# Tensor engine: earlier read of the recount flag near the end of stage 1, and the recount moved into the fallback branch of stage 2

A Trainium2 kernel in raw Bass, reviewed for correctness before it was run.

## The reference

~~~python
import numpy as np
import jax
import jax.numpy as jnp
def _softmax(x, axis=-1):
    return jax.nn.softmax(x, axis=axis)
def _gelu(x):
    return jax.nn.gelu(x, approximate=True)
def _silu(x):
    return jax.nn.silu(x)
def _sigmoid(x):
    return jax.nn.sigmoid(x)
def _layernorm(x, axis=-1, eps=1e-05):
    m = jnp.mean(x, axis=axis, keepdims=True)
    v = jnp.var(x, axis=axis, keepdims=True)
    return (x - m) / jnp.sqrt(v + eps)
def _scatter_add(tgt, idx, src, axis=0):
    return tgt.at[idx].add(src)
def _segment_sum(src, seg, n):
    return jax.ops.segment_sum(src, seg, n)
kernel_name = 'mk_gnn_preln_d1_gnn_r8_fece94'
def setup_inputs(seed: int=0):
    np.random.seed(seed)
    _w = jnp.asarray
    def _rec_inputs():
        import jax
        import jax.numpy as jnp
        _gk = jax.random.key(seed)
        x = -6.415e-05 + 1 * jax.random.normal(jax.random.fold_in(_gk, 1), (1250, 1024), jnp.float32)
        _s = jax.random.randint(jax.random.fold_in(_gk, 2), (20000,), 0, 1250, jnp.int32)
        _d = jax.random.randint(jax.random.fold_in(_gk, 3), (20000,), 0, 1250, jnp.int32)
        _loop = jnp.arange(1250, dtype=jnp.int32)
        src = jnp.concatenate([_s, _d, _loop])
        dst = jnp.concatenate([_d, _s, _loop])
        _o = jnp.argsort(dst, stable=True)
        src = src[_o]
        dst = dst[_o]
        return (x, src, dst)
    x, src, dst = _rec_inputs()
    def _L0_gnn_setup():
        import jax, jax.numpy as jnp
        import numpy as np
        N_NODES = 1250
        N_EDGES = 10000
        D = 1024
        def _sage_sum(h, src, dst, Ws, Wn, b):
            h_neigh = jax.ops.segment_sum(h[src], dst, num_segments=N_NODES)
            return h @ Ws + h_neigh @ Wn + b
        key = jax.random.key(seed)
        ks = jax.random.split(key, 8)
        s = 1.0 / np.sqrt(D)
        x = jax.random.normal(ks[0], (N_NODES, D), dtype=jnp.float32)
        edge_index = jax.random.randint(ks[1], (2, N_EDGES), 0, N_NODES, dtype=jnp.int32)
        Ws1 = jax.random.normal(ks[2], (D, D), dtype=jnp.float32) * s
        Wn1 = jax.random.normal(ks[3], (D, D), dtype=jnp.float32) * s
        b1 = jnp.zeros((D,), dtype=jnp.float32)
        Ws2 = jax.random.normal(ks[4], (D, D), dtype=jnp.float32) * s
        Wn2 = jax.random.normal(ks[5], (D, D), dtype=jnp.float32) * s
        b2 = jnp.zeros((D,), dtype=jnp.float32)
        return {'x': x, 'edge_index': edge_index, 'Ws1': Ws1, 'Wn1': Wn1, 'b1': b1, 'Ws2': Ws2, 'Wn2': Wn2, 'b2': b2}
    _L0_gnn_all = _L0_gnn_setup()
    _L0_gnn_in = {k: v for k, v in _L0_gnn_all.items() if k in ('Ws1', 'Wn1', 'b1', 'Ws2', 'Wn2', 'b2')}
    del _L0_gnn_all
    return {'x': x, 'src': src, 'dst': dst, 'L0_gnn_Ws1': _L0_gnn_in['Ws1'], 'L0_gnn_Wn1': _L0_gnn_in['Wn1'], 'L0_gnn_b1': _L0_gnn_in['b1'], 'L0_gnn_Ws2': _L0_gnn_in['Ws2'], 'L0_gnn_Wn2': _L0_gnn_in['Wn2'], 'L0_gnn_b2': _L0_gnn_in['b2']}
def reference(x, src, dst, L0_gnn_Ws1, L0_gnn_Wn1, L0_gnn_b1, L0_gnn_Ws2, L0_gnn_Wn2, L0_gnn_b2):
    import jax
    import jax.numpy as jnp
    def _L0_gnn_ref(x, edge_index, Ws1, Wn1, b1, Ws2, Wn2, b2):
        import jax, jax.numpy as jnp
        import numpy as np
        N_NODES = 1250
        N_EDGES = 10000
        D = 1024
        def _sage_sum(h, src, dst, Ws, Wn, b):
            h_neigh = jax.ops.segment_sum(h[src], dst, num_segments=N_NODES)
            return h @ Ws + h_neigh @ Wn + b
        src, dst = (edge_index[0], edge_index[1])
        h = _sage_sum(x, src, dst, Ws1, Wn1, b1)
        h = _sage_sum(h, src, dst, Ws2, Wn2, b2)
        return h
    edge_index = jnp.stack([src, dst])
    h = jnp.maximum(_layernorm(x, axis=-1), 0.0)
    x = x + _L0_gnn_ref(h, edge_index, L0_gnn_Ws1, L0_gnn_Wn1, L0_gnn_b1, L0_gnn_Ws2, L0_gnn_Wn2, L0_gnn_b2)
    return x
_drawn_inputs = setup_inputs
def setup_inputs(seed=0):
    import zlib
    import numpy as np
    out = dict(_drawn_inputs(seed))
    spreads = {'L0_gnn_b1': (0.0, 0.8), 'L0_gnn_b2': (0.0, 0.8)}
    factors = {}
    for name, (base, spread) in spreads.items():
        noise = np.random.default_rng([zlib.crc32(name.encode()), seed]).standard_normal(out[name].shape)
        drawn = base * np.exp(spread * noise) if base else spread * noise
        out[name] = jnp.asarray(drawn.astype(out[name].dtype))
    for name, factor in factors.items():
        out[name] = (out[name] * factor).astype(out[name].dtype)
    return out
~~~

## The kernel before

This version passed the check below.

Parts that the change does not touch are left out, as marked.

~~~python
import concourse.bass as bass
from concourse import mybir
from contextlib import ExitStack
F32 = mybir.dt.float32
F32R = mybir.dt.float32r
F16 = mybir.dt.float16
I32 = mybir.dt.int32
ALU = mybir.AluOpType
ACT = mybir.ActivationFunctionType
P = 128
N = 1250
D = 1024
E = 41250
KF = D // P
NT = -(-N // P)
LAST = N - (NT - 1) * P
NPAD = NT * P
HALF = D // 2
HI, LO = 0, 1
PRODUCTS = ((HI, HI), (HI, LO), (LO, HI))
CH = ((0, 416), (416, 416), (832, 418))
WIN = 16
NW = NPAD // WIN
WPT = P // WIN
ROW = 5
ROWX = 16
EROWS = E // ROW
SAMPLE = 3
EP = 125
EPP = E // EP
RPP = EPP // ROW
NSAMP = RPP // SAMPLE
KEY = WIN + 2
ANY = 8
NCOL = NT * WIN
GROUP = 3
NG = -(-NW // GROUP)
HOT = 4
NS = NW // 2
SPW = WPT // 2
SLAB_LAG = 6
EPS = 1e-5
EARLY = 8
LEAD, SPAN = 0, 80
LO_LAG = 8
HOT_AHEAD = 3
KB = KF // 2
MB = NT // 2
ROWS2 = MB * P
LEFT = {1: ((0, 0), (1, 1), ALU.add), 2: ((1, 0), (1, 1), ALU.add), 3: ((0, 0),), 4: ((1, 1),),
        5: ((0, 0), (0, 1), ALU.add), 6: ((1, 0), (0, 0), ALU.subtract), 7: ((0, 1), (1, 1), ALU.subtract)}
RIGHT = {1: ((0, 0), (1, 1), ALU.add), 2: ((0, 0),), 3: ((0, 1), (1, 1), ALU.subtract), 4: ((1, 0), (0, 0), ALU.subtract),
         5: ((1, 1),), 6: ((0, 0), (0, 1), ALU.add), 7: ((1, 0), (1, 1), ALU.add)}
TARGETS = {1: ((0, 0, ALU.add), (1, 1, ALU.add)), 2: ((1, 0, ALU.add), (1, 1, ALU.subtract)),
           3: ((0, 1, ALU.add), (1, 1, ALU.add)), 4: ((0, 0, ALU.add), (1, 0, ALU.add)),
           5: ((0, 0, ALU.subtract), (0, 1, ALU.add)), 6: ((1, 1, ALU.add),), 7: ((0, 0, ALU.add),)}
SEQUENCE = (("s", 3), ("s", 6), ("y", 7), ("s", 7), ("y", 4), ("s", 4), ("y", 1), ("s", 1), ("y", 5), ("s", 5),
            ("y", 2), ("s", 2), ("y", 3), ("y", 6))
STEPS = len(SEQUENCE) * KB
PARTIALS = len(SEQUENCE) * MB
BANKS2 = (6, 7, 0, 1, 2, 3, 4, 5)
PREP = 5
QUARTERS = ((0, 0), (1, 1), (0, 1), (1, 0))
SUMS = (1, 3, 6, 4, 7)
BATCHES = tuple((what, k) for what in ("s", "y") for k in range(KB))
NSUMS = len(BATCHES) * len(SUMS)
PARTS = 2 * (KF - 1) - 1
LOAD_AT = 2
def new_left(p):
    return p == 0 or SEQUENCE[p - 1][1] != SEQUENCE[p][1]
def left_number(p, k):
    return sum(new_left(q) for q in range(p)) * KB - (not new_left(p)) * KB + k
def left_is_sum(p):
    return len(LEFT[SEQUENCE[p][1]]) == 3
def right_is_sum(p):
    return len(RIGHT[SEQUENCE[p][1]]) == 3
def left_sums(p):
    return sum(KB for q in range(p + 1) if new_left(q) and left_is_sum(q))
def right_sums(n):
    return sum(right_is_sum(q // KB) for q in range(n))
def sum_of(n):
    what, m = SEQUENCE[n // KB]
    return BATCHES.index((what, n % KB)) * len(SUMS) + SUMS.index(m)
def prepared(part):
    return [i for i in range(NSUMS) if 1 + i * PARTS // NSUMS == part]
def evictions():
    seen = set()
    for p, (what, m) in enumerate(SEQUENCE):
        blocks = [(what, row, col) for row, col, _ in TARGETS[m]]
        for i in range(MB):
            for row, col, op in TARGETS[m]:
                yield p, i, row, col, op, "ACT" if what == "y" and (what, row, col) not in seen else "DVE"
        seen.update(blocks)
def evicted(engine, g):
    return sum(e[5] == engine and e[0] * MB + e[1] <= g for e in evictions())
def writes_of(what, row, col, i):
    seen, found = {"ACT": 0, "DVE": 0}, []
    for p, j, r, c, _, engine in evictions():
        seen[engine] += 1
        if (SEQUENCE[p][0], r, c, j) == (what, row, col, i):
            found.append((p, engine, seen[engine]))
    return found
def up(size):
    return -(-size // 32) * 32
def rows_of(t):
    return LAST if t == NT - 1 else P
def group_of(w):
    return w // GROUP
def last_of_group(w):
    return w % GROUP == GROUP - 1 or w == NW - 1
def slab_sequence():
    for i in (*range(EARLY, NT - 2), (NT - 2, NT - 1), (NT, NT + 1), *range(NT + 2, 2 * NT - 2)):
        tiles = i if isinstance(i, tuple) else (i,)
        yield from (("y1", tile, k) for k in range(KF) for tile in tiles)
    a, b = 2 * NT - 2, 2 * NT - 1
    yield from (("y1", i, k) for i in (a, b) for k in (5, 6))
    yield from (("y1", i, k) for i in (a, b) for k in (7, 0, 1, 2, 3, 4))
def first_slab(i):
    return 5 if i >= 2 * NT - 2 else 0
def last_slab(i):
    return 4 if i >= 2 * NT - 2 else KF - 1
def stage1_order():
    order, w = [], 0
    for n, slab in enumerate(slab_sequence()):
        order.append(slab)
        while w < NW and LEAD + (group_of(w) + 1) * GROUP * SPAN // NW <= n:
            order.append(("count", w))
            w += 1
    return order[:-12] + [("check",)] + order[-12:]
def y1_ends():
    events = stage1_order()
    return {max(p for p, e in enumerate(events) if e[:2] == ("y1", i)): i for i in range(EARLY, 2 * NT)}
def sync_order():
    ends = y1_ends()
    yield ("windows", EARLY - 1)
    for p, event in enumerate(stage1_order()):
        if event[:2] == ("y1", NT - 1):
            yield ("slab", event[2])
            if event[2] == 2:
                yield ("windows", EARLY)
        if event == ("y1", 2 * NT - 1, 6):
            yield ("w_st", 0)
        if p in ends and ends[p] == NT - 1:
            yield ("windows", EARLY + 1)
def scalar_order():
    ends = y1_ends()
    slabs = [p for p, event in enumerate(stage1_order()) if event[:2] == ("y1", NT - 1)]
    for p, event in enumerate(stage1_order()):
        if p in ends:
            yield ("y1", ends[p])
        if event[0] == "count" and last_of_group(event[1]):
            yield ("count", group_of(event[1]))
        if p - SLAB_LAG in slabs:
            yield ("slab", slabs.index(p - SLAB_LAG))
def vector_order():
    yield from (("hot", u) for u in range(HOT_AHEAD))
    slabs = [p for p, event in enumerate(stage1_order()) if event[:2] == ("y1", NT - 1)]
    for p, event in enumerate(stage1_order()):
        if event[0] == "count" and event[1] % 2 == 0 and event[1] // 2 + HOT_AHEAD < NS:
            yield ("hot", event[1] // 2 + HOT_AHEAD)
        if p - LO_LAG in slabs:
            yield ("slab", slabs.index(p - LO_LAG))
def gnn_kernel(nc, x, src, dst, ws1, wn1, b1, ws2, wn2, b2, out):
    edge_rows = nc.dram_tensor("edge_rows", (EROWS + P + 3, ROWX), F16, kind="Internal").ap()
    y1_dram = nc.dram_tensor("y1_dram", (N, D), F32, kind="Internal").ap()
    sums_dram = nc.dram_tensor("sums_dram", (NSUMS, P, 2, HALF), F32, kind="Internal").ap()
    ctx = ExitStack()
    with ctx:
        base = up(nc.sbuf_base)
        def at(name, shape, dt, offset):
            return nc.alloc_sbuf_tensor_at(name, shape, dt, offset=base + offset)
        def sem(name):
            return ctx.enter_context(nc.semaphore(name))
        AT0 = 2 * KF * NPAD * 4
        R0 = AT0 + NT * NPAD * 4
        W0 = R0 + 2 * HALF * 4 * NT
        HT = at("HT", [P, 2, KF, NPAD], F32R, 0)
        AT = at("AT", [P, NT, NPAD], F32R, AT0)
        xin = at("xin", [P, NT, D], F32, AT0)
        hbuf = at("hbuf", [P, 2, D], F32, AT0 + NT * D * 4)
        W = at("W", [P, KF, 2, HALF], F32R, W0)
        W_raw = at("W_raw", [P, KF, 2, HALF], F32, W0)
        o = R0
        hot_m = at("hot_m", [P, HOT, ROW, P, 2], F16, o); o += up(HOT * ROW * P * 2 * 2)
        hot_n = at("hot_n", [P, HOT, ROW, NCOL, 2], F16, o); o += up(HOT * ROW * NCOL * 2 * 2)
        HOT_END = o
        iota_m = at("iota_m", [P, P, 2], F16, o); o += up(P * 2 * 2)
        iota_n = at("iota_n", [P, NCOL, 2], F16, o); o += up(NCOL * 2 * 2)
        window_edges = at("window_edges", [P, NW, ROWX], F16, o); o += up(NW * ROWX * 2)
        pair_m = at("pair_m", [P, NS, ROW, 2], F16, o); o += up(NS * ROW * 2 * 2)
        pair_key = at("pair_key", [P, NS, ROW, 2], F16, o); o += up(NS * ROW * 2 * 2)
        win_start = at("win_start", [P, NW], F16, o); o += up(NW * 2)
        row_f = at("row_f", [1, NW], F32, o); o += up(NW * 4)
        row_i = at("row_i", [1, NW], I32, o); o += up(NW * 4)
        ident = at("ident", [P, P], F32, o); o += up(P * 4)
        edge_f16 = at("edge_f16", [EP, RPP, ROWX], F16, o); o += up(RPP * ROWX * 2)
        edge_ints = at("edge_ints", [EP, 2, EPP], I32, o); o += up(2 * EPP * 4)
        src_parts = at("src_parts", [EP, 2, EPP], I32, o); o += up(2 * EPP * 4)
        samples = at("samples", [EP, NSAMP, NW], F16, o); o += up(NSAMP * NW * 2)
        pad_row = at("pad_row", [P, ROWX], F16, o); o += up(ROWX * 2)
        assert o <= W0, o - W0
        any_cols = at("any_cols", [P, NT, P], F32, R0)
        o = R0 + NT * P * 4
        edges = at("edges", [EP, RPP, 3, ROW], F32, o); o += up(EPP * 3 * 4)
        any_m = at("any_m", [P, 2, P], F16, o); o += up(2 * P * 2)
        any_n = at("any_n", [P, 2, NT * P], F16, o); o += up(2 * NT * P * 2)
        any_iota = at("any_iota", [P, NT, P], F16, o); o += up(NT * P * 2)
        any_key = at("any_key", [EP, RPP, ROW], F32, o); o += up(EPP * 4)
        zeros = at("zeros", [P, P], F16, o); o += up(P * 2)
        assert o <= HOT_END, o - HOT_END
        o = W0 + KF * 2 * HALF * 4
        y1_out = at("y1_out", [P, 2, HALF], F32, o); o += up(2 * HALF * 4)
        C0 = o
        h1T = at("h1T", [P, KF, NPAD], F32, R0)
        ST0 = W0 + 5 * 2 * HALF * 4
        W_st = at("W_st", [P, 2, KF, P], F32R, ST0)
        W_st_raw = at("W_st_raw", [P, 2, KF, P], F32, ST0)
        y_st = at("y_st", [P, 2, NT, P], F32R, ST0 + 2 * D * 4)
        y_st_raw = at("y_st_raw", [P, 2, NT, P], F32, ST0 + 2 * D * 4)
        left = at("left", [P, KB, 2, ROWS2], F32R, W0)
        left_sum = at("left_sum", [P, KB, 2, ROWS2], F32, W0)
        prep = at("prep", [P, PREP, 2, HALF], F32R, W0)
        prep_sum = at("prep_sum", [P, PREP, 2, HALF], F32, W0)
        quarters = at("quarters", [P, len(QUARTERS), HALF], F32, ST0 + 2 * D * 4 + 2 * NPAD * 4)
# ... lines 225 to 236 left out
        degree = at("degree", [P, NG], F32, o); o += up(NG * 4)
        check = at("check", [P, 1], F32, o); o += 32
        ones = at("ones", [P, 1], F32, o); o += 32
        ones_f16 = at("ones_f16", [P, 1], F16, o); o += 32
# ... lines 241 to 243 left out
        flag_f = at("flag_f", [P, 1], F32, o); o += 32
        flag = at("flag", [1, 1], I32, o); o += 32
        assert base + o <= nc.sbuf_usable_end, (base + o, nc.sbuf_usable_end)
        PS = ctx.enter_context(nc.psum_tensor("PS", [P, 8, 512], F32))
        PSF = PS[:, :, :].rearrange("p b n -> p (b n)")
# ... lines 249 to 260 left out
        y1_done = sem("y1_done"); y1_freed = sem("y1_freed"); y1_saved = [sem(f"y1_saved_{i}") for i in range(2)]
        check_ready = sem("check_ready"); check_summed = sem("check_summed"); flag_ready = sem("flag_ready")
        g_self = sem("g_self"); g_ready = sem("g_ready"); g_free = sem("g_free"); g_counts = sem("g_counts"); g_saved = sem("g_saved"); g_written = sem("g_written")
        wst_in = sem("wst_in"); wst_hi = sem("wst_hi"); wst_lo = sem("wst_lo"); wst_used = sem("wst_used")
# ... lines 265 to 276 left out
        COUNT_BANKS = (4, 5)
        ACH = ((0, 4), (4, 4), (8, 2))
        CHBANK = ((0, 1, 2), (3, 4, 5))
        def h1_block(row, col, k):
            return h1T[:, col * KB + k, row * ROWS2:(row + 1) * ROWS2]
        def result(what, row, col, i):
            return (s2 if what == "s" else y2)[:, row * MB + i, col * HALF:(col + 1) * HALF]
        def wait_step(engine, n):
            p, k = divmod(n, KB)
            if k == KB - 1:
                engine.wait_ge(tile_done, (p + 1) * MB)
            else:
                engine.wait_ge(step_done, p * (KB - 1) + k + 1)
        block = ctx.enter_context(nc.Block())
        @block.sync
        def _(sp):
            def slab_used(k):
                if k == KF - 1:
                    sp.wait_ge(y1_done, NT)
                else:
                    sp.wait_ge(w_used, k + 1)
            def load_w(m, half, k):
# ... lines 299 to 312 left out
            for t in range(2, NT):
                load_x_tile(t)
            with nc.allow_non_contiguous_dma("4 KB bias as a column for each feature tile"):
                sp.dma_start(b1_sb[:, :], b1.rearrange("(k p) -> p k", p=P)).then_inc(consts_in, 16)
            sp.wait_ge(setup, 2)
# ... lines 318 to 321 left out
            def load_windows(a):
                _, rows = nc.values_load_multi_w_load_instructions(
                    row_i[0:1, a * WPT:(a + 1) * WPT], engines=(mybir.EngineType.SP,), min_val=0, max_val=EROWS,
                    skip_runtime_bounds_check_because="a count of sampled edges times 3, less 3 and at least 0: at most EROWS - 3")
                for j in range(WPT):
# ... lines 327 to 334 left out
            for what, n in sync_order():
                if what == "slab":
                    slab_used(n)
                    load_w(wn1, 1, n)
                elif what == "w_st":
                    sp.wait_ge(w_used, KF - 1 + 2)
                    load_w_st()
                else:
                    load_windows(n)
            sp.wait_ge(flag_ready, 1)
            redo = sp.value_load(flag[0:1, 0:1], min_val=0, max_val=1)
            with sp.If(redo != 0):
                sp.wait_ge(counts_saved, NG)
                for t in range(NT):
                    sp.wait_ge(g_saved, t + 1)
                    sp.dma_start(AT[:, :, t * P:(t + 1) * P].bitcast(F32), any_cols[:, :, :]).then_inc(g_written, 16)
            def quarter(what, row, col, k, to):
                return sp.dma_start(to, (ws2 if what == "s" else wn2)[row * HALF + k * P:row * HALF + (k + 1) * P,
                                                                      col * HALF:(col + 1) * HALF])
            def load_quarters(batch):
# ... lines 355 to 368 left out
            def load_right(n):
                if n >= KB:
                    wait_step(sp, n - KB)
                elif n == KB - 1:
                    sp.wait_ge(h1_done, KF)
                if right_is_sum(n // KB):
                    sp.dma_start(right[:, KB - 1 - n % KB, :, :].bitcast(F32), sums_dram[sum_of(n), :, :, :]).then_inc(right_in[n % KB], 16)
                else:
                    what, m = SEQUENCE[n // KB]
                    quarter(what, *RIGHT[m][0], n % KB, right_sum[:, KB - 1 - n % KB, LO, :]).then_inc(right_in[n % KB], 16)
# ... lines 379 to 404 left out
        def _(pool):
# ... lines 406 to 449 left out
            for a in range(NT):
# ... lines 451 to 453 left out
                def in_pairs(field):
                    return rows[:, :, field * ROW:(field + 1) * ROW].rearrange("p (u e) i -> p u e i", e=2)
                def pairs(tile):
                    return tile[:, a * SPW:(a + 1) * SPW, :, :].rearrange("p u i e -> p u e i")
                nc.gpsimd.tensor_copy(pairs(pair_m), in_pairs(0))
                nc.gpsimd.tensor_tensor(place, place, win_start[:, a * WPT:(a + 1) * WPT].unsqueeze(2).to_broadcast([P, WPT, ROW]),
# ... lines 460 to 492 left out
            for n in range(STEPS):
                (p, k), m = divmod(n, KB), SEQUENCE[n // KB][1]
                if new_left(p) and left_is_sum(p):
                    wait_step(pool, n - KB)
                    a, b, op = LEFT[m]
                    pool.wait_ge(h1_freed, 1 + 3 + 3 * (KB if a[1] == b[1] == 0 else KF))
                    nc.gpsimd.tensor_tensor(left_sum[:, k, LO, :], h1_block(*a, k), h1_block(*b, k), op).then_inc(left_summed, 1)
                if 3 * KB <= n < 3 * KB + NT:
                    add_bias(n - 3 * KB)
        @block.scalar
        def _(act):
# ... lines 504 to 552 left out
            def load_y_st(j):
                if j:
                    act.wait_ge(h1_done, j)
                else:
                    act.wait_ge(y1_saved[0], NT * 16)
                    act.wait_ge(y1_saved[1], NT * 16)
# ... lines 559 to 572 left out
            for what, n in scalar_order():
                if what == "slab":
                    w_high(KF + n, n)
                elif what == "count":
                    save_counts(n)
                else:
                    if n == 2 * NT - 1:
                        w_st_high(0)
                    save_y1(n)
            act.wait_ge(flag_ready, 1)
            redo = act.value_load(flag[0:1, 0:1], min_val=0, max_val=1)
            with act.If(redo != 0):
                for t in range(NT):
                    act.wait_ge(g_counts, t + 1)
# ... lines 587 to 622 left out
            def y2_split_high(half, t):
                r = rows_of(t)
                act.wait_ge(left_summed, left_sums(10 if half == 0 else len(SEQUENCE) - 1))
                act.wait_ge(dve_evicted, writes_of("y", t // MB, half, t % MB)[-1][2])
                nc.scalar.activation(y2_high[:r, 1 - half, t, :], y2[:r, t, half * HALF:(half + 1) * HALF],
# ... lines 628 to 631 left out
            for n in range(STEPS):
# ... lines 633 to 637 left out
                if new_left(p):
                    if left_is_sum(p):
                        act.wait_ge(left_summed, left_sums(p) - KB + k + 1)
                        whole = left_sum[:, k, LO, :]
                    else:
                        if n >= KB:
                            wait_step(act, n - KB)
                        act.wait_ge(h1_freed, 1 + 3 + 3 * (KF if n >= KB else KB))
                        whole = h1_block(*LEFT[m][0], k)
                    nc.scalar.activation(left[:, k, HI, :], whole, ACT.Copy).then_inc(left_hi, 1)
# ... lines 648 to 658 left out
        def _(dve):
# ... lines 660 to 685 left out
            def cast_edges():
# ... lines 687 to 690 left out
                def column(part):
                    return edge_f16[:, :, part * ROW:(part + 1) * ROW]
                nc.vector.tensor_copy(column(2), edge_ints[:, 1, :].rearrange("p (r c) -> p r c", c=ROW)).then_inc(edges_cast, 1)
                dve.wait_ge(src_split, 1)
# ... lines 695 to 735 left out
            for what, n in vector_order():
                if what == "hot":
                    one_hots(n)
                else:
                    if n == 0:
                        dve.wait_ge(w_lo, KF)
                    w_low(KF + n, n)
            dve.wait_ge(counts_saved, NG)
            nc.vector.reduce_sum(check[:, 0:1], degree[:, :], axis=mybir.AxisListType.X).then_inc(check_ready, 1)
            dve.wait_ge(check_summed, 1)
            chain(nc.vector.tensor_scalar(flag_f[0:1, 0:1], PS[0:1, 0, 0:1], float(E), None, ALU.not_equal))
            nc.vector.tensor_copy(flag[0:1, 0:1], flag_f[0:1, 0:1]).then_inc(flag_ready, 1)
            dve.wait_ge(flag_ready, 1)
            redo = dve.value_load(flag[0:1, 0:1], min_val=0, max_val=1)
            with dve.If(redo != 0):
                nc.vector.tensor_copy(edges[:, :, :, :].rearrange("p r a c -> p r (a c)"), edge_f16[:, :, 0:3 * ROW])
                for c in range(NT):
# ... lines 753 to 755 left out
                for t in range(NT):
# ... lines 757 to 764 left out
                    dve.wait_ge(g_self, NT + 3 * t + 3)
                    with dve.Fori(0, RPP // 2) as pair:
                        for q in range(2 * ROW):
                            odd, i = divmod(q, ROW)
# ... lines 769 to 788 left out
            def evict(p, tiles):
                what = SEQUENCE[p][0]
                for q, i, row, col, op, engine in evictions():
                    if q == p and i in tiles and engine == "DVE":
                        g, t = p * MB + i, row * MB + i
                        r = rows_of(t) if what == "s" else P
                        earlier = [w for w in writes_of(what, row, col, i) if w[0] < p]
                        if earlier:
                            dve.wait_ge(dve_evicted if earlier[-1][1] == "DVE" else act_evicted, earlier[-1][2])
                        else:
                            dve.wait_ge(x2_biased[col], t + 1)
                        dve.wait_ge(tile_done, g + 1)
# ... lines 801 to 805 left out
                r, c = rows_of(t), slice(half * HALF, (half + 1) * HALF)
                dve.wait_ge(y2_hi, half * NT + t + 1)
                nc.vector.tensor_tensor(y2_low[:r, t, c], y2[:r, t, c], y2_high[:r, 1 - half, t, :].bitcast(F32),
                                        ALU.subtract).then_inc(y2_lo, 1)
            for n in range(STEPS):
                (p, k), m = divmod(n, KB), SEQUENCE[n // KB][1]
                if n == KB:
                    for t in range(NT):
                        add_bias(t)
                if k == 2 and n >= KB:
                    evict(p - 1, range(2))
                if new_left(p):
                    dve.wait_ge(left_hi, left_number(p, k) + 1)
                    whole = left_sum[:, k, LO, :] if left_is_sum(p) else h1_block(*LEFT[m][0], k)
                    nc.vector.tensor_tensor(left[:, k, LO, :], whole, left[:, k, HI, :].bitcast(F32),
                                            ALU.subtract).then_inc(left_lo, 1)
                if not right_is_sum(p):
                    dve.wait_ge(right_hi, n - right_sums(n) + 1)
                    nc.vector.tensor_tensor(right[:, KB - 1 - k, LO, :], right_sum[:, KB - 1 - k, LO, :],
                                            right[:, KB - 1 - k, HI, :].bitcast(F32), ALU.subtract).then_inc(right_lo, 1)
                if k == 2 and n >= KB:
                    evict(p - 1, range(2, MB))
                if 11 * KB <= n < 11 * KB + NT:
                    y2_split_low(0, n - 11 * KB)
            evict(len(SEQUENCE) - 1, range(MB))
            for t in range(NT):
                y2_split_low(1, t)
            for half in range(2):
                for t in range(NT):
                    g, r = PARTIALS + half * NT + t, rows_of(t)
                    c = s2[:r, t, half * HALF:(half + 1) * HALF]
                    dve.wait_ge(dve_evicted, done[0])
                    dve.wait_ge(tile_done, g + 1)
                    nc.vector.tensor_tensor(c, c, PS[:r, BANKS2[g % 8], :], ALU.add).then_inc(out_ready, 1)
        @block.tensor
        def _(pe):
            def count_window(w):
                g, col, (u, e) = group_of(w), w % GROUP * NCOL, divmod(w, 2)
                pe.wait_ge(hot_ready, u + 1)
                if w % GROUP == 0 and g >= 2:
                    pe.wait_ge(counts_saved, g - 1)
                for i in range(ROW):
                    ins = nc.tensor.matmul(PS[:, COUNT_BANKS[g % 2], col:col + NCOL], hot_m[:, u % HOT, i, :, e],
                                           hot_n[:, u % HOT, i, :, e], start=i == 0, stop=i == ROW - 1)
                ins.then_inc(hot_free, 1)
            def slab_products(bank, t, k, first, last):
                r = rows_of(t)
                for m, (a, b) in enumerate(PRODUCTS):
                    ins = nc.tensor.matmul(PS[:r, bank, :], HT[:, a, k, t * P:t * P + r], W[:, k, b, :],
                                           start=first and m == 0, stop=last and m == 2)
                return ins
            def y1_products(i, k, first, last):
                (half, t), bank = divmod(i, NT), BR1 + i % Y1_BANKS
                if first:
                    pe.wait_ge(y1_freed, i + 1)
                    pe.wait_ge(ht_lo, t + 1)
                if t == 0:
                    pe.wait_ge(w_lo, half * KF + k + 1)
                ins = slab_products(bank, t, k, first, last)
                if last:
                    ins.then_inc(y1_done, 1)
                elif t == NT - 1:
                    ins.then_inc(w_used, 1)
            pe.wait_ge(setup, 6)
            def transposes(t):
                r = rows_of(t)
                pe.wait_ge(h_ready, t + 1)
                if t >= 2:
                    pe.wait_ge(ht_lo, t - 1)
                for k in range(KF):
                    c = 2 * (t % 2) * 512 + k * P
                    last = nc.tensor.transpose(PSF[:, c:c + r], hbuf[:r, t % 2, k * P:(k + 1) * P], ident[:r, :r])
                last.then_inc(h_turned, 1)
            transposes(0)
            for i in range(EARLY):
                for k in range(KF):
                    y1_products(i, k, k == 0, k == KF - 1)
                    if i == 0 and k == 1:
                        transposes(1)
                    if k == 3:
                        transposes(i + 2)
                    if i == 1 and k == 1:
                        pe.wait_ge(sampled, 1)
                        for q in range(NSAMP):
                            ins = nc.tensor.matmul(PS[0:1, 5, 0:NW], ones_f16[:EP, :], samples[:, q, :],
                                                   start=q == 0, stop=q == NSAMP - 1)
                        ins.then_inc(counted, 1)
            pe.wait_ge(ht_lo, NT)
            for what, *rest in stage1_order():
                n, step = (rest + [None])[0], rest[1:]
                if what == "y1":
                    i, k = n, step[0]
                    y1_products(i, k, k == first_slab(i), k == last_slab(i))
                elif what == "count":
                    count_window(n)
                else:
                    pe.wait_ge(check_ready, 1)
                    nc.tensor.matmul(PS[0:1, 0, 0:1], ones[:, :], check[:, :], start=True, stop=True).then_inc(check_summed, 1)
            pe.wait_ge(flag_ready, 1)
            redo = pe.value_load(flag[0:1, 0:1], min_val=0, max_val=1)
            with pe.If(redo != 0):
                for t in range(NT):
                    if t:
                        pe.wait_ge(g_saved, t)
                    pe.wait_ge(g_ready, t * EPP + 1)
                    for bank, (c, n) in enumerate(ACH):
                        nc.tensor.matmul(PS[:, bank, 0:n * P], zeros[:EP, :], any_n[:EP, 0, c * P:(c + n) * P], start=True, stop=False)
                    with pe.Fori(0, RPP // 2) as pair:
                        for q in range(2 * ROW):
                            pe.wait_ge(g_ready, pair * (2 * ROW) + (t * EPP + q + 1))
                            for bank, (c, n) in enumerate(ACH):
                                ins = nc.tensor.matmul(PS[:, bank, 0:n * P], any_m[:EP, q % 2, :],
                                                       any_n[:EP, q % 2, c * P:(c + n) * P], start=False, stop=False)
                            ins.then_inc(g_free, 1)
                    for bank, (c, n) in enumerate(ACH):
                        ins = nc.tensor.matmul(PS[:, bank, 0:n * P], zeros[:EP, :], any_iota[:EP, c:c + n, :],
                                               start=False, stop=True)
                    ins.then_inc(g_counts, 1)
                pe.wait_ge(g_written, 16 * NT)
            def feature_tile(j, parity, dt):
                banks = CHBANK[parity]
                pe.wait_ge(h1_freed, j * 3 + 1)
                pe.wait_ge(wst_lo, j + 1)
                for k in range(KF):
                    for m, (a, b) in enumerate(PRODUCTS):
                        for c, (o_, w_) in enumerate(CH):
                            ins = nc.tensor.matmul(PS[:, banks[c], 0:w_], W_st[:, a, k, :], HT[:, b, k, o_:o_ + w_],
                                                   start=k == 0 and m == 0, stop=False)
                ins.then_inc(wst_used, 1)
                pe.wait_ge(yst_lo, j * 2 + 2)
                for s in range(NT):
                    r = rows_of(s)
                    for part in (HI, LO):
                        for c, (o_, w_) in enumerate(CH):
                            ins = nc.tensor.matmul(PS[:, banks[c], 0:w_], y_st[:r, part, s, :].bitcast(dt),
                                                   AT[:r, s, o_:o_ + w_].bitcast(dt),
                                                   start=False, stop=s == NT - 1 and part == LO)
                ins.then_inc(h1_done, 1)
            def bank_free(g):
                if g < 8:
                    if g >= 2:
                        pe.wait_ge(h1_freed, 1 + 3 + 3 * (KF if BANKS2[g] > 2 else KF - 1))
                elif g - 8 < PARTIALS:
                    pe.wait_ge(act_evicted, evicted("ACT", g - 8))
                    pe.wait_ge(dve_evicted, evicted("DVE", g - 8))
                else:
                    pe.wait_ge(out_ready, g - 8 - PARTIALS + 1)
            def partial_products(p):
                for k in range(KB):
                    pe.wait_ge(left_lo, left_number(p, k) + 1)
                    if right_is_sum(p):
                        pe.wait_ge(right_in[k], 16 * (p + 1))
                    else:
                        pe.wait_ge(right_lo, p * KB + k - right_sums(p * KB) + 1)
                    for i in range(MB):
                        g = p * MB + i
                        if k == 0:
                            bank_free(g)
                        for j, (a, b) in enumerate(PRODUCTS):
                            ins = nc.tensor.matmul(PS[:, BANKS2[g % 8], :], left[:, k, a, i * P:(i + 1) * P], right[:, KB - 1 - k, b, :],
                                                   start=k == 0 and j == 0, stop=k == KB - 1 and j == 2)
                        if k == KB - 1:
                            ins.then_inc(tile_done, 1)
                    if k < KB - 1:
                        ins.then_inc(step_done, 1)
            def neighbours(half, t, dt):
                g = PARTIALS + half * NT + t
                bank_free(g)
                for s in range(NT):
                    r = rows_of(s)
                    if t == 0:
                        pe.wait_ge(y2_lo, half * NT + s + 1)
                    for part in (HI, LO):
                        y = y2_high[:r, 1 - half, s, :] if part == HI else y2_low[:r, s, half * HALF:(half + 1) * HALF]
                        ins = nc.tensor.matmul(PS[:rows_of(t), BANKS2[g % 8], :],
                                               AT[:r, s, t * P:t * P + rows_of(t)].bitcast(dt), y.bitcast(dt),
                                               start=s == 0 and part == HI, stop=s == NT - 1 and part == LO)
                ins.then_inc(tile_done, 1)
            for want, dt in ((0, F32R), (1, F32)):
                with pe.If(redo == want):
                    for j in range(KF):
                        feature_tile(j, j % 2, dt)
                    for p in range(len(SEQUENCE)):
                        partial_products(p)
                    for half in range(2):
                        for t in range(NT):
                            neighbours(half, t, dt)
def kernel(x, src, dst, L0_gnn_Ws1, L0_gnn_Wn1, L0_gnn_b1, L0_gnn_Ws2, L0_gnn_Wn2, L0_gnn_b2):
    import numpy as np
    import concourse.bacc as bacc
    from concourse.bass_utils import run_bass_kernel_spmd
    nc = bacc.Bacc("TRN2", target_bir_lowering=False, num_devices=1, dynamic_dma_scratch_size=1024)
    arrays, args = {}, []
    for name, a in (("x", x), ("src", src), ("dst", dst), ("ws1", L0_gnn_Ws1), ("wn1", L0_gnn_Wn1), ("b1", L0_gnn_b1),
                    ("ws2", L0_gnn_Ws2), ("wn2", L0_gnn_Wn2), ("b2", L0_gnn_b2)):
        a = np.ascontiguousarray(a)
        arrays[name + "_in"] = a
        args.append(nc.dram_tensor(name + "_in", a.shape, mybir.dt.from_np(a.dtype), kind="ExternalInput").ap())
    args.append(nc.dram_tensor("out_0", (N, D), F32, kind="ExternalOutput").ap())
    gnn_kernel(nc, *args)
    r = run_bass_kernel_spmd(nc, [arrays], core_ids=[0])
    return r.results[0]["out_0"]
~~~

## The change

The tensor engine should no longer stop between stage 1 and stage 2 to wait for the recount flag, load it and branch around the recount. A new "flag" event in `stage1_order()` makes it wait for and load the flag while five slab products of the last `y1` tile are still to be issued. The recount becomes a function called at the head of the `redo == 1` branch, so the usual path meets only one branch before `feature_tile(0, ...)`.

~~~diff
--- before.py
+++ after.py
@@ -125,9 +125,9 @@
         order.append(slab)
         while w < NW and LEAD + (group_of(w) + 1) * GROUP * SPAN // NW <= n:
             order.append(("count", w))
             w += 1
-    return order[:-12] + [("check",)] + order[-12:]
+    return order[:-12] + [("check",)] + order[-12:-5] + [("flag",)] + order[-5:]
 def y1_ends():
     events = stage1_order()
     return {max(p for p, e in enumerate(events) if e[:2] == ("y1", i)): i for i in range(EARLY, 2 * NT)}
 def sync_order():
@@ -897,14 +897,15 @@
                     i, k = n, step[0]
                     y1_products(i, k, k == first_slab(i), k == last_slab(i))
                 elif what == "count":
                     count_window(n)
-                else:
+                elif what == "check":
                     pe.wait_ge(check_ready, 1)
                     nc.tensor.matmul(PS[0:1, 0, 0:1], ones[:, :], check[:, :], start=True, stop=True).then_inc(check_summed, 1)
-            pe.wait_ge(flag_ready, 1)
-            redo = pe.value_load(flag[0:1, 0:1], min_val=0, max_val=1)
-            with pe.If(redo != 0):
+                else:
+                    pe.wait_ge(flag_ready, 1)
+                    redo = pe.value_load(flag[0:1, 0:1], min_val=0, max_val=1)
+            def recount():
                 for t in range(NT):
                     if t:
                         pe.wait_ge(g_saved, t)
                     pe.wait_ge(g_ready, t * EPP + 1)
@@ -982,8 +983,10 @@
                                                start=s == 0 and part == HI, stop=s == NT - 1 and part == LO)
                 ins.then_inc(tile_done, 1)
             for want, dt in ((0, F32R), (1, F32)):
                 with pe.If(redo == want):
+                    if want:
+                        recount()
                     for j in range(KF):
                         feature_tile(j, j % 2, dt)
                     for p in range(len(SEQUENCE)):
                         partial_products(p)
~~~

## The check

The check is the build for the chip, then a run in the instruction-level simulator with its race detector on. The run must end, and the outputs must be finite and agree with the reference within bounds. The ways it can end:

A. it passes
B. a data race: two accesses to the same memory (SBUF, PSUM or DRAM) that nothing orders, a PSUM bank conflict among them
C. a semaphore race: a wait that different increments can meet, or an increment or clear that is not ordered with a wait and can change what the wait sees
D. deadlock or hang: instructions wait on each other for ever, whether the build finds the cycle, the simulator stops, or the run times out
E. NaN or inf turns up in an output or on the way
F. wrong values: finite, but they differ from the reference by more than the check allows
G. a read of memory that was never written or still holds another tile's data, or an access out of bounds
H. the build refuses the kernel: no space, an operand or instruction that the hardware rules do not allow, or a check of the builder such as low-precision accumulation
I. the chip stops the program with an error

## The review, before the run

**Deadlock from the earlier wait.** This is the largest risk, because the tensor engine now blocks on `flag_ready` with work outstanding.
- `slab_sequence()` yields 12 tiles × 8 = 96 slabs. The last count group (26) needs `27*3*80//80 = 81 <= n`, so every count event precedes slab 82.
- `order[-12:]` is therefore only slabs: (18; 7,0..4), then (19; 7,0..4). The flag event falls after (19,7) and before (19,0..4).
- `flag_ready` comes from VectorE after `counts_saved >= NG`, `check_ready` and `check_summed`. At "check", seven slabs earlier, the tensor engine already waited for `check_ready`, so all counts are saved by then.
- After `check_summed`, VectorE runs only the compare and the `tensor_copy` that increments `flag_ready`. Neither needs tile 18 or 19.
- ScalarE waits for `flag_ready` only after `save_y1(19)`, and SyncE after its own list. VectorE waits on neither there, so there is no cycle.

**Other users of the event list.** `y1_ends`, `sync_order`, `scalar_order` and `vector_order` all enumerate `stage1_order()`.
- `("flag",)[:2]` equals no `("y1", i)`, and `event[0] == "count"` is false for it.
- Only the last five positions shift, and `y1_ends` recomputes its keys from the same list, so `save_y1(19)` stays last.
- The `SLAB_LAG` and `LO_LAG` tests look 6 and 8 events behind the tile 9 slabs, near the start of the list.
- `("y1", 2 * NT - 1, 6)`, which triggers `load_w_st`, precedes the check and does not move.
- In the tensor loop, `(rest + [None])[0], rest[1:]` handles a one-element tuple, and the `elif`/`else` separates check from flag.

**Semaphore counts.** The change adds and removes no increment. `w_used` is still 7 from tile 9 plus 2 at (19,6), which meets `KF - 1 + 2`. `y1_done` reaches 20 as before. `flag_ready` has one increment and its waits ask for 1.

**Ordering into stage 2.**
- The old late wait covered AT (through `counts_saved`), count banks 4 and 5, and VectorE's read of `PS[0:1, 0, 0:1]` before `feature_tile(0)` reuses bank 0.
- Waiting earlier for the same increment gives the same happens-before edge, and everything that relied on it still comes later in the tensor stream.
- Signals sent after the wait, such as the last `y1_done`, now carry more ordering, not less.

**Open PSUM group.** Tile 19's accumulation group is paused by the wait. No matmul is issued between (19,7) and (19,0), so nothing can clear its written bits. The Trainium skill's PSUM page says a `first_mm` clears only its own bank and quadrants, and that accumulation continues where bits are set. The check matmul with `start=True` already ran while tiles 18 and 19 were open in the passing version.

**Register life.** `redo` is loaded once on the tensor engine and used by `pe.If(redo == want)`. The intervening slab products have constant addresses and waits. The value already had to survive the first branch body before. `flag` is written only by VectorE, before the increment.

**Fallback path.**
- With `redo == 1` the `want == 0` body is skipped. `recount()` then runs whole, ending in `pe.wait_ge(g_written, 16 * NT)`, before any `feature_tile`. This is the old order.
- The inner `Fori` was already inside an `If`. `ins`, `bank`, `c` and `n` are local to `recount`, and `if want:` is a build-time test.
- Windows average about 528 edges against a capacity of 640, so the usual input should take `redo == 0`.

**Numerics, shapes and space.** No operand, dtype, allocation or arithmetic order changes.

**Least trusted place.** It is the flag wait in the middle of tile 19, since any VectorE work before the flag that needed tile 19 would hang. The shown VectorE stream between the check and the flag has none. Omitted code that indexed `stage1_order()` by a fixed position would be the other exposure, but every visible user searches by content.

Chances: A 0.93, B 0.02, C 0.01, D 0.02, E 0.002, F 0.008, G 0.003, H 0.005, I 0.002.

Forecast: A

## The result

The version passed the check. It also gave the right result on a Trainium2 chip.

## An earlier try

An earlier version of this change deadlocked:

~~~text
DeadlockException: Deadlock detected!
simulate(): machine quiescent with 30 timeline(s) still parked — deadlock:
  core 0 I-1215: parked on SemWait { wait: SyncWait { sync_type: semaphore, id: 159, ant_name: Some("y1_done"), wait_mode: sem_ge_imm, wait_value: Some(20), wait_reg: None }, receive_overhead_ns: 8 }
  core 0 I-1772: parked on DeviceAcquire { device: Engine { engine: Activation, component: WAIT_STAGE }, role: OTHER, parts: DeviceParts { mask: 65535, mode: 0 } }
  core 0 I-1772: parked on SemWait { wait: SyncWait { sync_type: semaphore, id: 157, ant_name: Some("hot_free"), wait_mode: sem_ge_imm, wait_value: Some(86), wait_reg: None }, receive_overhead_ns: 8 }
  core 0 I-1774: parked on DeviceAcquire { device: Engine { engine: Activation, component: WAIT_STAGE }, role: OTHER, parts: DeviceParts { mask: 65535, mode: 0 } }
  core 0 I-2555: parked on SemWait { wait: SyncWait { sync_type: semaphore, id: 158, ant_name: Some("counts_saved"), wait_mode: sem_ge_imm, wait_value: Some(27), wait_reg: None }, receive_overhead_ns: 7 }
  core 0 I-2557: parked on DeviceAcquire { device: Engine { engine: DVE, component: WAIT_STAGE }, role: OTHER, parts: DeviceParts { mask: 65535, mode: 0 } }
[cut]
~~~

From that version to this one:

~~~diff
--- before.py
+++ after.py
@@ -120,19 +120,19 @@
 def last_slab(i):
     return 4 if i >= 2 * NT - 2 else KF - 1
 def stage1_order():
     order, w = [], 0
     for n, slab in enumerate(slab_sequence()):
         order.append(slab)
         while w < NW and LEAD + (group_of(w) + 1) * GROUP * SPAN // NW <= n:
             order.append(("count", w))
             w += 1
-    return order[:-20] + [("check",)] + order[-20:-8] + [("flag",)] + order[-8:]
+    return order[:-12] + [("check",)] + order[-12:-5] + [("flag",)] + order[-5:]
 def y1_ends():
     events = stage1_order()
     return {max(p for p, e in enumerate(events) if e[:2] == ("y1", i)): i for i in range(EARLY, 2 * NT)}
 def sync_order():
     ends = y1_ends()
     yield ("windows", EARLY - 1)
     for p, event in enumerate(stage1_order()):
         if event[:2] == ("y1", NT - 1):
             yield ("slab", event[2])
~~~

## Which parts matter

Each of these was run through the same check:

- the change without its part at lines 986 to 986 (from `for j in range(KF):`) of the kernel before: passed the check

## Why

The riskiest place is the tensor engine's new stop inside tile 19: `pe.wait_ge(flag_ready, 1)` now precedes work that the same engine still has to issue. It holds if nothing needed to raise `flag_ready` lies behind that wait.

**Counting the list.** `slab_sequence()` yields 16 + 16 + 48 + 4 + 12 = 96 slabs, numbered 0 to 95. `NW` is 80 and `NG` is 27. Group 25 (windows 75 to 77) enters once n reaches 26·3·80//80 = 78, and group 26 (windows 78 and 79) once n reaches 81. Read from slab 78, the list is: slab 78, windows 75, 76, 77, slabs 79, 80, 81, windows 78, 79, then slabs 82 to 95. So the last 14 entries are slabs only.

**The check.** `order[:-12]` ends with slab 83, which is tile 19, k = 6. All 80 windows come before `("check",)`. VectorE's `dve.wait_ge(counts_saved, NG)` can be met, and it then raises `check_ready`. The tensor engine's wait for that has no missing work behind it.

**The flag.** `order[-12:-5]` is slabs 84 to 90: tile 18's last six and tile 19 at k = 7. Between `check_summed` and `flag_ready`, the VectorE code shown runs the compare (inside `chain`, whose body is not printed) and `nc.vector.tensor_copy(flag[0:1, 0:1], flag_f[0:1, 0:1]).then_inc(flag_ready, 1)`. Neither needs slabs 91 to 95.

**The earlier try decides how narrow this is.** It used `order[:-20] + [("check",)]`. Entry −20 is window 77, so the check stood before windows 77, 78 and 79. In code order the tensor engine reached `pe.wait_ge(check_ready, 1)` first, with those three windows behind it. VectorE's `check_ready` follows its wait for 27 saved groups, and ScalarE could not save groups 25 and 26. The log shows a wait on `counts_saved` with `wait_value: Some(27)`, which by the code shown is VectorE's, and ScalarE parked on `hot_free` at 86. The value 86 would fit group 25 if `hot_free` starts with 8 credits; that line is left out. The tensor engine's own line is not in the printed part of the log. By this count, −14 is the earliest cut that leaves no window behind the check, and −15 would put the check before window 79 (not run).

**The other orders.** `("flag",)` matches no `("y1", i)` and no `"count"`, so it only shifts the last five positions. `y1_ends()` recomputes its keys from the same list, and `scalar_order()` still yields tile 19 last.

**The open accumulation group.** Tile 19 is paused between k = 7 and k = 0 with no matmul issued in between. By the Trainium skill's page on PSUM, only TensorE instructions change the written bits, so the wait itself leaves them as they were.

**Ordering into stage 2.** The same increment is awaited, only earlier, so every later matmul still follows VectorE's read of `PS[0:1, 0, 0:1]` and the saved counts.

**What is not settled.** Leaving out the two lines that call `recount()` also passed. On the check's input the flag is therefore evidently 0, and the moved recount was not exercised. By reading, it precedes every `feature_tile` and ends with `pe.wait_ge(g_written, 16 * NT)`, as before. Its execution with `redo == 1` is not run. No timing is shown, so the gain is open too.

## On a chip

The version also gave the right result on a Trainium2 chip, so the usual path is not left to the simulator alone. The run with the `recount()` call left out shows that the check does not reach the fallback; whether that path works on a chip rests on nothing shown.

## The review in hindsight

The forecast of A was right. The step that decided it was the count `27*3*80//80 = 81 <= n`, from which the review concluded that every count event precedes slab 82 and that `order[-12:]` holds only slabs. The same count explains why the earlier try with `order[:-20]` deadlocked.

The review then followed VectorE from `check_summed` to `flag_ready` and found nothing there that needs tile 18 or 19, which closes the new wait. Its estimate of about 528 edges per window against 640 slots, hence `redo == 0`, agrees with the run that passed without the `recount()` call. No step in it is contradicted by the runs.

## What to carry to other kernels

When a wait is moved earlier in an engine's stream, list what the awaited signal needs and confirm that none of it is issued by the same engine after the wait. Where the position is a slice from the end of a generated list, write out that tail: here a cut of 12 left no count window behind the check, while a cut of 20 left three count windows there and deadlocked. If removing a fallback's code leaves the check passing, the check has not shown that the fallback works when taken, so its order must be established by reading or by an input that triggers it.
